# A change to a kernel

A Trainium2 kernel in raw Bass. Each change is traced through the code before it is run; then its result is given, and at the end why.

## The inputs

From the reference program:

~~~python
kernel_name = 'mk_flamingo_gated_d1_seqx_r4_a6e964'
~~~

The reference program's inputs, by name, type and shape:

~~~text
x: float32 [4, 512, 512]
ctx_1024: float32 [4, 512, 256]
g_xattn: float32 [1]
g_ffn: float32 [1]
L0_xattn_Wq: float32 [128, 256]
L0_xattn_bq: float32 [128]
L0_xattn_Wk: float32 [128, 256]
L0_xattn_bk: float32 [128]
L0_ffn_wg_router: float32 [32, 512]
L0_ffn_w_gate: float32 [32, 512, 352]
L0_ffn_w_up: float32 [32, 512, 352]
L0_ffn_w_down: float32 [32, 352, 512]
L0_ffn_ws_gate: float32 [512, 704]
L0_ffn_ws_up: float32 [512, 704]
L0_ffn_ws_down: float32 [704, 512]
~~~

## The kernel

This version passes the check below. Parts that the changes do not touch are left out, as marked.

~~~python
from contextlib import ExitStack
import concourse.bass as bass
from concourse import mybir
F32 = mybir.dt.float32
F32R = mybir.dt.float32r
BF16 = mybir.dt.bfloat16
I32 = mybir.dt.int32
ALU = mybir.AluOpType
ACT = mybir.ActivationFunctionType
AX = mybir.AxisListType.X
P = 128
EPS = 1e-5
TOPK = 6
GATE, UP, DOWN = range(3)
def gated_attention_moe(nc, x, ctx_in, g_xattn, g_ffn, Wq, bq, Wk, bk, wg_router, w_gate, w_up, w_down,
                        ws_gate, ws_up, ws_down, out):
    B, L, D = x.shape
    CX = ctx_in.shape[2]
    E, _, F = w_gate.shape
    T = B * L
    NT = T // P
    LT = L // P
    KD = D // P
    KC = CX // P
    KF = -(-F // P)
    FR = F - (KF - 1) * P
    HALVES = ws_gate.shape[1] // F
    CAP = 2 * (T * TOPK // E)
    NBLK = CAP // P
    MAIN = 4
    NCOL = NBLK + 1
    OTHERS = T // P
    ZERO_ROW = T
    NV = 6
    SH = NT * HALVES
    assert HALVES == 2 and LT == 4 and KD == 4 and D == 512 and NBLK == 6 and SH == E and E % 2 == 0
    xn_dram = nc.dram_tensor("xn_rows", (T + P, D), F32, kind="Internal").ap()
# ... lines 38 to 40 left out
    with ExitStack() as stack:
        def sb(name, shape, dt=F32):
            return stack.enter_context(nc.sbuf_tensor(name, shape, dt))
        def sem(name):
            return stack.enter_context(nc.semaphore(name))
        bank = [stack.enter_context(nc.psum_tensor(f"bank{i}", [P, 512], F32)) for i in range(8)]
        x_sb = sb("x_sb", [P, NT, D])
# ... lines 48 to 53 left out
        ones_bf = sb("ones_bf", [P, P], BF16)
        before = sb("before", [P, P], BF16)
# ... lines 56 to 67 left out
        def stage_a_memory():
            inner = ExitStack()
            def sa(name, shape, dt=F32):
                return inner.enter_context(nc.sbuf_tensor(name, shape, dt))
# ... lines 72 to 91 left out
        def stage_b_memory():
            inner = ExitStack()
            def sa(name, shape, dt=F32):
                return inner.enter_context(nc.sbuf_tensor(name, shape, dt))
# ... lines 96 to 120 left out
        inner_a, A = stage_a_memory()
# ... lines 122 to 124 left out
        inner_b, S = stage_b_memory()
# ... lines 126 to 132 left out
        tanh_done = sem("tanh_done")
        tp_psum = sem("tp_psum")
        tp_hi = sem("tp_hi")
        tp_lo = sem("tp_lo")
        qk_psum = sem("qk_psum")
        qk_hi = sem("qk_hi")
        qk_lo = sem("qk_lo")
        stat_link = sem("stat_link")
# ... lines 141 to 154 left out
        logit_link = sem("logit_link")
        logit_done = sem("logit_done")
# ... lines 157 to 203 left out
        REST = NBLK - MAIN
        TURNS = ["ctx0", "ctx1", "xn0", "x0", "x1", "x2", "att0", "xn1", "att1", "att2", "xn2", "att3", "xn3", "x3"]
        BACK = [t for t in TURNS if t[:2] == "xn"]
        FRONT = [t for t in TURNS if t not in BACK]
        UNITS = 2 + len(FRONT) + (B - 1) * len(TURNS) + len(BACK)
        class Round:
            def __init__(self, f, b):
                self.f, self.b = f, b
                self.turns = TURNS if f is not None and b is not None else FRONT if b is None else BACK
                if b is None:
                    self.base = 2
                elif f is None:
                    self.base = UNITS - len(BACK)
                else:
                    self.base = 2 + len(FRONT) + b * len(TURNS)
            def unit(self, name):
                k = self.turns.index(name)
                return self.base + k, k % 2 + (0 if self.f is not None else 3)
            def logits(self, lt):
                if self.f is not None:
                    return bank[2 + lt % 2][:, 0:2 * E]
                return bank[5][:, 2 * E * (lt % 2):2 * E * (lt % 2 + 1)]
        def shared_piece(n, p):
            f0 = n * F
            if p == DOWN:
                return ws_down[f0:f0 + F, :]
            return (ws_gate, ws_up)[p][:, f0:f0 + F]
        def expert_piece(e, p):
            return (w_gate, w_up, w_down)[p][bass.ds(e, 1), :, :].rearrange("a d f -> (a d) f")
        def main_added(eng):
            eng.wait_ge(added[0], 16 * (E * MAIN // 2))
            eng.wait_ge(added[1], 16 * (E * MAIN // 2))
        def most_rows(eng):
            eng.wait_ge(most_ready, 1)
            return eng.value_load(S["most_i"][0:1, 0:1], min_val=0, max_val=T)
        def rest_of_expert(eng, e, four, three):
            with eng.If(eng.value_load(S["rows_i"][0:1, bass.ds(e, 1)], min_val=0, max_val=T) > (MAIN - 1) * P):
                four()
            with eng.Else():
                three()
        def pass_event(eng, event, before, n=1):
            eng.wait_ge(event, before)
            eng.sem_inc(event, n)
        def main_experts(eng, expert, last_tables):
            last_tables(0)
            expert(0, 0, 2, lambda: last_tables(1))
            last_tables(2)
            expert(1, 1, 2, lambda: last_tables(3))
            last_tables(4)
            with eng.Fori(1, E // 2 - 1) as i:
                expert(2 * i, 0, 2)
                expert(2 * i + 1, 1, 2)
            expert(E - 2, 0, 1)
            expert(E - 1, 1, 0)
        def wait_last_tables(eng):
            def last_tables(k):
                if k == 4:
                    eng.wait_ge(tab_done, E // 4)
            return last_tables
# ... lines 263 to 266 left out
        @block.sync
        def _(sp):
            def load_ctx(b):
                sp.dma_start(A["ctx_sb"][:], ctx_rows[bass.ds(b * L, L), :].rearrange("(t p) c -> p t c", p=P)
                             ).then_inc(ctx_loaded, 16)
            def load_x(b):
                sp.dma_start(x_sb[:, b * LT:(b + 1) * LT, :],
                             x_rows[b * L:(b + 1) * L, :].rearrange("(t p) d -> p t d", p=P)).then_inc(x_in[b], 16)
            def load_raw(src, p, n):
                if isinstance(n, int) and n == 0:
                    pass
                else:
                    sp.wait_ge(w_ready, 3 * n - 2 + p)
                if p < DOWN:
                    sp.dma_start(raw[p][:], src.rearrange("(c p) f -> p c f", p=P)).then_inc(raw_in[p], 16)
                else:
                    sp.dma_start(raw[p][:, 0:KF - 1, :],
                                 src[0:(KF - 1) * P, :].rearrange("(c p) d -> p c d", p=P)).then_inc(raw_in[p], 16)
                    sp.dma_start(raw[p][0:FR, KF - 1, :], src[(KF - 1) * P:F, :]).then_inc(raw_in[p], 16)
            sp.dma_start(A["wqk"][:, 0, :], Wq).then_inc(wqk_loaded, 16)
            sp.dma_start(A["wqk"][:, 1, :], Wk).then_inc(wqk_loaded, 16)
# ... lines 288 to 302 left out
            first = Round(0, None)
            sp.wait_ge(tp_psum, first.unit("ctx1")[0] + 1)
            load_ctx(1)
            for p in range(3):
                load_raw(shared_piece(1, p), p, 1)
            def store_xn(b):
                for lt in range(LT):
                    sp.wait_ge(xn_done, b * LT + lt + 1)
                    sp.dma_start(xn_dram[bass.ds((b * LT + lt) * P, P), :], A["xn"][lt % 2][:]
                                 ).then_inc(xn_stored[lt % 2], 16)
            def store_and_load(b, more):
                if more:
                    sp.wait_ge(tp_psum, Round(b + 1, b).unit("ctx1")[0] + 1)
                    load_ctx(b + 2)
                store_xn(b)
            with sp.Fori(0, B - 2) as b:
                store_and_load(b, True)
            store_xn(B - 2)
            store_xn(B - 1)
            for p in range(3):
                load_raw(expert_piece(0, p), p, 2)
            def store_shared(t):
                sp.wait_ge(shared_added, t + 1)
                sp.dma_start(out_rows[bass.ds(t * P, P), :],
                             x_sb[:, bass.ds(t, 1), :].rearrange("p a d -> p (a d)")).then_inc(shared_stored, 16)
            with sp.Fori(0, NT - 1) as t:
                store_shared(t)
            load_raw(expert_piece(1, GATE), GATE, 3)
# ... lines 331 to 338 left out
                def load_whole(e):
                    for p in range(2):
                        sp.dma_start(raw[p][:], expert_piece(e, p).rearrange("(c p) f -> p c f", p=P)
                                     ).then_inc(o_w_in, 16)
                    src = expert_piece(e, DOWN)
                    sp.dma_start(raw[DOWN][:, 0:KF - 1, :],
                                 src[0:(KF - 1) * P, :].rearrange("(c p) d -> p c d", p=P)).then_inc(o_w_in, 16)
                    sp.dma_start(raw[DOWN][0:FR, KF - 1, :], src[(KF - 1) * P:F, :]).then_inc(o_w_in, 16)
# ... lines 347 to 352 left out
        def _(pool):
            for q in range(2):
                pool.memset(A["xn"][q][:], 0.0).then_inc(consts_done, 1)
            pool.memset(ident[:], 0.0).then_inc(consts_done, 1)
            pool.memset(ones_bf[:], 1.0).then_inc(consts_done, 1)
            pool.memset(A["minus_half"][:], -0.5).then_inc(consts_done, 1)
            pool.wait_ge(consts_done, 5)
# ... lines 360 to 399 left out
            def free_xg(X):
                pool.wait_ge(xT_psum, X - 1)
            def load_xg(X, par):
                pool.dma_start(S["xg"][par][:], xn_dram[bass.ds(X * P, P), :]).then_inc(xg_in[par], 16)
            pool.wait_ge(tp_lo, UNITS - len(BACK))
            for q in range(2):
                pool.wait_ge(xn_stored[q], 16 * 2)
                load_xg(q, q)
            for lt in range(LT):
                inv_std((B - 1) * (1 + LT) + 1 + lt, LT + lt, 1)
            pool.wait_ge(tp_lo, UNITS)
            for q in range(2):
                pool.wait_ge(xn_stored[q], 16 * (1 + NT // 2))
# ... lines 413 to 417 left out
            def index(r, k, e, j):
                pool.tensor_copy(S["add_idx"][k][:], S["add_tab"][:, bass.ds(e * NBLK + j, 1)])
                pool.tensor_copy(S["idx"][k][:], S["row_tab"][:, bass.ds(e * NBLK + j, 1)]).then_inc(idx_done, 1)
            def gather(r, k):
                pool.wait_ge(idx_done, r + 1)
                free_xg(NT + r)
                pool.nop(nofuse=True)
                pool.indirect_dma_start(out=S["xg"][k % 2][:], out_offset=None, in_=xn_dram,
                                        in_offset=bass.IndirectOffsetOnAxis(ap=S["idx"][k][:], axis=0)
                                        ).then_inc(xg_in[k % 2], 16)
            def load_block(e, q, j):
                index(MAIN * e + j, MAIN * q + j, e, j)
                gather(MAIN * e + j, MAIN * q + j)
            def scatter(e, q, j):
                k = MAIN * q + j
                pool.wait_ge(y_scaled, MAIN * e + j + 1)
                if isinstance(e, int) and e == 0 and j == 0:
                    pool.wait_ge(shared_stored, 16 * NT)
                else:
                    block_added(e, j - 1)
                pool.nop(nofuse=True)
                pool.indirect_dma_start(out=out_rows, in_=S["ys"][k % 2][:], in_offset=None,
                                        out_offset=bass.IndirectOffsetOnAxis(ap=S["add_idx"][k][:], axis=0),
                                        compute_op=ALU.add).then_inc(added[k % 2], 16)
            def block_added(e, j):
                pool.wait_ge(added[j % 2], 16 * ((MAIN // 2) * e + (j + 2) // 2))
            def pass_transfer(k, event):
                pool.nop(nofuse=True)
                pool.dma_start(S["unused"][0:1, k:k + 1], xn_dram[T:T + 1, 0:1]).then_inc(event, 16)
            def pool_expert(e, q, left, beside=lambda: None):
                def nxt(j):
                    if left:
                        load_block(e + 1, 1 - q, j)
                beside()
                def four():
                    load_block(e, q, 3)
                    scatter(e, q, 0)
                    for j in range(3):
                        nxt(j)
                        scatter(e, q, j + 1)
                def three():
                    pass_event(pool, idx_done, MAIN * e + 3)
                    pool.wait_ge(xg_in[1], 16 * (NT // 2 + (MAIN // 2) * e + 1))
                    pass_transfer(0, xg_in[1])
                    for j in range(3):
                        nxt(j)
                        scatter(e, q, j)
                    block_added(e, 2)
                    pass_transfer(1, added[1])
# ... lines 467 to 474 left out
            with pool.If(most_rows(pool) > MAIN * P):
                with pool.Fori(0, E) as e:
                    for j in range(REST):
# ... lines 478 to 488 left out
                        pool.indirect_dma_start(out=out_rows, in_=o_y[:], in_offset=None,
                                                out_offset=bass.IndirectOffsetOnAxis(ap=S["add_idx"][0][:], axis=0),
                                                compute_op=ALU.add).then_inc(o_added, 16)
                        pool.wait_ge(o_added, 16 * (q + 1))
        @block.scalar
        def _(act):
            def round_unit(u, par, dst, cols=512, shape=None):
                act.wait_ge(tp_psum, u + 1)
                src = bank[par][:, 0:cols]
                act.activation(dst, src if shape is None else shape(src), ACT.Copy).then_inc(tp_hi, 1)
            chunks = lambda v: v.rearrange("p (c t) -> p c t", t=P)
            round_unit(0, 0, A["wqkT"][0][:].rearrange("p a c d -> p (a c) d"), shape=chunks)
            round_unit(1, 1, A["routT"][:, :, 0, :], KD * E, lambda v: v.rearrange("p (c e) -> p c e", e=E))
            def weight_hi(n, slot, p, after_gu=None, after_down=None):
                act.wait_ge(raw_in[p], 16 * (n + 1) if p < DOWN else 32 * (n + 1))
                if p < DOWN and after_gu is not None:
                    act.wait_ge(gu_done, after_gu)
# ... lines 506 to 514 left out
            def do_silu(g):
                act.wait_ge(gu_done, g + 1)
                if not (isinstance(g, int) and g == 0):
                    act.wait_ge(h_done, g)
                act.activation(S["silu"][:], bank[1][:, 0:F], ACT.Silu).then_inc(silu_done, 1)
            def xT_hi_part(X, par):
                act.wait_ge(xT_psum, X + 1)
                act.activation(S["xT"][0][par][:], chunks(bank[0][:]), ACT.Copy).then_inc(xT_hi, 1)
            def act_round(f, b, n):
                R = Round(f, b)
                def turned(name, dst, shape=chunks):
                    if name in R.turns:
                        round_unit(*R.unit(name), dst, shape=shape)
                def ctx_hi(c):
                    turned(f"ctx{c}", A["ctxT"][0][:, c, :], None)
                def qk_hi_part(j):
                    if f is None:
                        return
                    act.wait_ge(qk_psum, 2 * f + j + 1)
                    act.activation(A["qkT"][0][:, j, :], bank[2 + j][:], ACT.Identity, bias=A["b_qk"][:, j:j + 1]
                                   ).then_inc(qk_hi, 1)
                def norm_x(lt):
                    if f is None:
                        return
                    act.wait_ge(rstd_done, (1 + LT) * f - (LT if not isinstance(f, int) or f else 0) + 1)
                    act.activation(A["xl"][:, lt, :], x_sb[:, bass.ds(f * LT + lt, 1), :].rearrange("p a d -> p (a d)"),
                                   ACT.Identity, bias=A["shift"][:, lt:lt + 1], scale=A["rstd"][:, lt:lt + 1]
                                   ).then_inc(xl_done, 1)
                def soft(mt):
                    if f is None:
                        return
                    act.wait_ge(max_done, f * LT + mt + 1)
                    if mt >= 2:
                        act.wait_ge(tp_psum, R.unit(f"att{mt - 2}")[0] + 1)
                    act.activation(A["prob"][mt % 2][:], bank[4 + mt % 2][:], ACT.Exp,
                                   bias=A["neg_max"][:, mt:mt + 1], accum_out=A["psum_row"][:, mt:mt + 1]
                                   ).then_inc(exp_done, 1)
                def norm_prob(mt):
                    if f is None:
                        return
                    act.wait_ge(recip_done, f * LT + mt + 1)
                    act.activation(A["prob"][mt % 2][:], A["prob"][mt % 2][:], ACT.Copy,
                                   scale=A["r_row"][:, mt:mt + 1]).then_inc(prob_done, 1)
                def norm_x2(lt):
                    if b is None:
                        return
                    act.wait_ge(rstd_done, b * (1 + LT) + 3 + lt - (1 if f is None else 0))
                    act.wait_ge(xn_stored[lt % 2], 16 * (1 + (LT // 2) * b + lt // 2))
                    act.activation(A["xn"][lt % 2][:], x_sb[:, bass.ds(b * LT + lt, 1), :].rearrange("p a d -> p (a d)"),
                                   ACT.Identity, bias=A["shift"][:, LT + lt:LT + lt + 1],
                                   scale=A["rstd"][:, LT + lt:LT + lt + 1]).then_inc(xn_done, 1)
                def route_exp(lt):
                    if b is None:
                        return
                    tile = b * LT + lt
                    act.wait_ge(top_done, tile + 1)
                    act.activation(expd[:, bass.ds(tile, 1), :].rearrange("p a e -> p (a e)"), A["logit"][:, lt, :],
                                   ACT.Exp, bias=A["neg_top"][:, lt:lt + 1], accum_out=denom[:, bass.ds(tile, 1)]
                                   ).then_inc(rexp_done, 1)
                def xn_hi(lt):
                    turned(f"xn{lt}", A["xnT"][0][lt % 2][:])
                def x_hi(lt):
                    turned(f"x{lt}", A["xlT"][0][:, lt, :, :])
                def att_hi(mt):
                    turned(f"att{mt}", A["attT"][0][:, :, mt * P:(mt + 1) * P])
                def weights(p):
                    if n is not None:
                        weight_hi(n, n, p)
# ... lines 583 to 623 left out
            act.wait_ge(small_loaded, 16 * 4)
            act.activation(tanh_g[:], g_raw[:], ACT.Tanh).then_inc(tanh_done, 1)
            act_round(0, None, 0)
            with act.Fori(0, B - 1) as b:
                act_round(b + 1, b, None)
            act_round(None, B - 1, 1)
            def hT_hi_part(g):
                act.wait_ge(hT_psum, g + 1)
                src = chunks(bank[3][:, 0:KF * P])
                act.activation(S["hT"][0][:, 0:KF - 1, :], src[:, 0:KF - 1, :], ACT.Copy).then_inc(hT_hi, 1)
                act.activation(S["hT"][0][0:FR, KF - 1, :], src[0:FR, KF - 1, :], ACT.Copy).then_inc(hT_hi, 1)
            def scale_y(e, j):
                act.wait_ge(down_done, SH + MAIN * e + j + 1)
                if not (isinstance(e, int) and e == 0 and j < 2):
                    act.wait_ge(added[j % 2], 16 * ((MAIN // 2) * e + j // 2))
                act.activation(S["ys"][j % 2][:], bank[4][:], ACT.Copy,
                               scale=S["w_tab"][:, bass.ds(e * NBLK + j, 1)]).then_inc(y_scaled, 1)
            act.wait_ge(tp_lo, UNITS)
            act.wait_ge(logit_psum, NT)
            def act_shared(i, last):
                for j in range(4):
                    g = 4 * i + j
                    if not (isinstance(i, int) and i == 0 and j == 0):
                        do_silu(g)
                    if j % 2 == 1:
                        xT_hi_part(2 * i + j // 2 + 1, (j // 2 + 1) % 2)
                    if last and j >= 2:
                        weight_hi(2, 0, j - 2, after_gu=SH - 1)
                    hT_hi_part(g)
                    if last and j == 3:
                        weight_hi(2, 0, DOWN, after_down=SH - 1)
# ... lines 655 to 661 left out
                def silu(e, j):
                    do_silu(SH + MAIN * e + j)
                def x_hi(e, j):
                    xT_hi_part(NT + MAIN * e + j, j % 2)
                def h_hi(e, j):
                    hT_hi_part(SH + MAIN * e + j)
                def weights(p):
                    if left:
                        weight_hi(e + 3, 1 - q, p, after_gu=SH + MAIN * e, after_down=SH + MAIN * e)
                def next_step_0():
                    if left:
                        h_hi(e + 1, 0)
                    if left == 2:
                        weight_hi(e + 4, q, 0, after_gu=SH + MAIN * (e + 1))
# ... lines 676 to 721 left out
            with act.If(most_rows(act) > MAIN * P):
                with act.Fori(0, E) as e:
                    for j in range(REST):
# ... lines 725 to 734 left out
                        act.activation(o_y[:], bank[4][:], ACT.Copy,
                                       scale=S["w_tab"][:, bass.ds(e * NBLK + MAIN + j, 1)]).then_inc(o_scaled, 1)
                act.wait_ge(o_scaled, REST * E)
        @block.vector
        def _(dve):
            chunks = lambda v: v.rearrange("p (c t) -> p c t", t=P)
            def rest_unit(u, par, hi, lo, cols=512, shape=None):
                dve.wait_ge(tp_hi, u + 1)
                src = bank[par][:, 0:cols]
                dve.tensor_tensor(lo, src if shape is None else shape(src), hi, ALU.subtract).then_inc(tp_lo, 1)
            rest_unit(0, 0, A["wqkT"][0][:].rearrange("p a c d -> p (a c) d"),
                      A["wqkT"][1][:].rearrange("p a c d -> p (a c) d"), shape=chunks)
            rest_unit(1, 1, A["routT"][:, :, 0, :], A["routT"][:, :, 1, :], KD * E,
                      lambda v: v.rearrange("p (c e) -> p c e", e=E))
            def weight_lo(n, slot, p):
                if p < DOWN:
                    dve.wait_ge(w_hi_done, 4 * n + p + 1)
                    dve.tensor_tensor(w_lo[slot][p][:], raw[p][:], w_hi[slot][p][:], ALU.subtract
                                      ).then_inc(w_ready, 1)
                else:
                    dve.wait_ge(w_hi_done, 4 * n + 4)
                    dve.tensor_tensor(w_lo[slot][p][:, 0:KF - 1, :], raw[p][:, 0:KF - 1, :],
                                      w_hi[slot][p][:, 0:KF - 1, :], ALU.subtract)
                    dve.tensor_tensor(w_lo[slot][p][0:FR, KF - 1, :], raw[p][0:FR, KF - 1, :],
                                      w_hi[slot][p][0:FR, KF - 1, :], ALU.subtract).then_inc(w_ready, 1)
            def make_h(g):
                dve.wait_ge(silu_done, g + 1)
                if not (isinstance(g, int) and g == 0):
                    dve.wait_ge(hT_psum, g)
                dve.tensor_tensor(S["h"][:], bank[2][:, 0:F], S["silu"][:], ALU.mult).then_inc(h_done, 1)
            def xT_lo_part(X, par):
                dve.wait_ge(xT_hi, X + 1)
                dve.tensor_tensor(S["xT"][1][par][:], chunks(bank[0][:]), S["xT"][0][par][:], ALU.subtract
                                  ).then_inc(xT_lo, 1)
            def dve_round(f, b, n):
                R = Round(f, b)
                def turned(name, hi, lo, shape=chunks):
                    if name in R.turns:
                        rest_unit(*R.unit(name), hi, lo, shape=shape)
                def ctx_lo(c):
                    turned(f"ctx{c}", A["ctxT"][0][:, c, :], A["ctxT"][1][:, c, :], None)
                def xn_lo(lt):
                    turned(f"xn{lt}", A["xnT"][0][lt % 2][:], A["xnT"][1][lt % 2][:])
                def x_lo(lt):
                    turned(f"x{lt}", A["xlT"][0][:, lt, :, :], A["xlT"][1][:, lt, :, :])
                def att_lo(mt):
                    turned(f"att{mt}", A["attT"][0][:, :, mt * P:(mt + 1) * P], A["attT"][1][:, :, mt * P:(mt + 1) * P])
                stats_before = (LT * f + LT * f - LT if not isinstance(f, int) or f else 0) if f is not None else None
                def stats_x():
                    if f is None:
                        return
                    for lt in range(LT):
                        dve.bn_stats(A["stats"][:, lt, :],
                                     x_sb[:, bass.ds(f * LT + lt, 1), :].rearrange("p a d -> p (a d)")
                                     ).then_inc(stat_link, 1)
                    dve.wait_ge(stat_link, stats_before + LT)
                    dve.nop(nofuse=True)
                    for lt in range(LT):
                        ins = dve.bn_aggr(A["mv"][:, lt, :], A["stats"][:, lt, :])
                    ins.then_inc(stats_done, 1)
                def qk_lo_part(j):
                    if f is None:
                        return
                    dve.wait_ge(qk_hi, 2 * f + j + 1)
                    dve.scalar_tensor_tensor(A["qkT"][1][:, j, :], bank[2 + j][:], A["b_qk"][:, j:j + 1],
                                             A["qkT"][0][:, j, :].bitcast(F32), ALU.add, ALU.subtract).then_inc(qk_lo, 1)
                def row_max(mt):
                    if f is None:
                        return
                    dve.wait_ge(energy_done, f * LT + mt + 1)
                    dve.tensor_reduce(A["neg_max"][:, mt:mt + 1], bank[4 + mt % 2][:], AX, ALU.max, negate=True
                                      ).then_inc(max_done, 1)
                def recip(mt):
                    if f is None:
                        return
                    dve.wait_ge(exp_done, f * LT + mt + 1)
                    dve.reciprocal(A["r_row"][:, mt:mt + 1], A["psum_row"][:, mt:mt + 1]).then_inc(recip_done, 1)
                def add_attended(lt):
                    if b is None:
                        return
                    tile = b * LT + lt
                    row = x_sb[:, bass.ds(tile, 1), :].rearrange("p a d -> p (a d)")
                    dve.wait_ge(attend_done, tile + 1)
                    dve.scalar_tensor_tensor(row, bank[6 + lt % 2][:], tanh_g[:, 0:1], row, ALU.mult, ALU.add
                                             ).then_inc(x2_done, 1)
                    dve.wait_ge(x2_done, tile + 1)
                    dve.nop(nofuse=True)
                    dve.bn_stats(A["stats"][:, LT + lt, :], row).then_inc(stat_link, 1)
                    dve.wait_ge(stat_link, LT * (b + 2) + LT * b + lt + 1 if f is not None else LT * B + LT * b + lt + 1)
                    dve.nop(nofuse=True)
                    dve.bn_aggr(A["mv"][:, LT + lt, :], A["stats"][:, LT + lt, :]).then_inc(stats_done, 1)
                def best(lt):
                    if b is None:
                        return
                    dve.wait_ge(logit_psum, b * LT + lt + 1)
                    ps = R.logits(lt)
                    dve.tensor_copy(A["logit_lo"][:], ps[:, E:2 * E]).then_inc(logit_link, 1)
                    dve.wait_ge(logit_link, b * LT + lt + 1)
                    dve.tensor_tensor(A["logit"][:, lt, :], ps[:, 0:E], A["logit_lo"][:], ALU.add).then_inc(logit_done, 1)
                    dve.wait_ge(logit_done, b * LT + lt + 1)
                    dve.nop(nofuse=True)
                    dve.max(A["top8"][:, lt, :], A["logit"][:, lt, :]).then_inc(top_link, 1)
                    dve.wait_ge(top_link, b * LT + lt + 1)
                    dve.nop(nofuse=True)
                    dve.max_index(A["top_at"][:, lt, :], A["top8"][:, lt, :], A["logit"][:, lt, :]
                                  ).then_inc(index_done, 1)
                    dve.tensor_scalar(A["neg_top"][:, lt:lt + 1], A["top8"][:, lt, 0:1], -1.0, None, ALU.mult
                                      ).then_inc(top_done, 1)
                def keep_top():
                    if b is None:
                        return
                    dve.wait_ge(index_done, (b + 1) * LT)
                    dve.tensor_copy(top_f[:, bass.ds(b * LT, LT), :], A["top_at"][:]).then_inc(top_kept, 1)
                def weights(p):
                    if n is not None:
                        weight_lo(n, n, p)
# ... lines 851 to 887 left out
                xn_lo(2)
                att_lo(3)
                best(2)
                xn_lo(3)
                x_lo(3)
                best(3)
                keep_top()
            dve.wait_ge(x_in[0], 16)
            dve_round(0, None, 0)
            for q in range(1, B):
                dve.wait_ge(x_in[q], 16)
            with dve.Fori(0, B - 1) as b:
                dve_round(b + 1, b, None)
            dve_round(None, B - 1, 1)
            step = [0]
            def link(ins):
                step[0] += 1
                ins.then_inc(route, 1)
                dve.wait_ge(route, step[0])
# ... lines 907 to 911 left out
            def hT_lo_part(g):
                dve.wait_ge(hT_hi, 2 * g + 2)
                src = chunks(bank[3][:, 0:KF * P])
                dve.tensor_tensor(S["hT"][1][:, 0:KF - 1, :], src[:, 0:KF - 1, :], S["hT"][0][:, 0:KF - 1, :],
                                  ALU.subtract)
                dve.tensor_tensor(S["hT"][1][0:FR, KF - 1, :], src[0:FR, KF - 1, :], S["hT"][0][0:FR, KF - 1, :],
                                  ALU.subtract).then_inc(hT_lo, 1)
            def add_shared(t):
                dve.wait_ge(down_done, 2 * t + 2)
                row = x_sb[:, bass.ds(t, 1), :].rearrange("p a d -> p (a d)")
                dve.scalar_tensor_tensor(row, bank[4][:], tanh_g[:, 1:2], row, ALU.mult, ALU.add
                                         ).then_inc(shared_added, 1)
# ... lines 924 to 940 left out
            def finish_tables(i):
# ... lines 942 to 956 left out
                dve.wait_ge(tab_link, 6 * i + 2)
                dve.tensor_tensor(S["u2"][:], S["u1"][:], tab[:, :, 5, 0:NBLK], ALU.add).then_inc(tab_link, 1)
                dve.wait_ge(tab_link, 6 * i + 4)
                dve.tensor_tensor(S["v2"][:], row, S["v1"][:], ALU.subtract).then_inc(tab_link, 1)
                flat = lambda v: v[:].rearrange("p e a -> p (e a)")
                cols = bass.ds(4 * NBLK * i, 4 * NBLK)
# ... lines 963 to 970 left out
            def mark_chosen(ks):
                iota_all = iota_e[:].rearrange("p (a e) -> p a e", a=1).to_broadcast([P, NT, E])
                for k in ks:
                    at_k = top_f[:, :, k:k + 1].to_broadcast([P, NT, E])
                    link(dve.tensor_tensor(S["mask" if k == 0 else "hit"][:], iota_all, at_k, ALU.is_equal))
                    if k:
                        link(dve.tensor_tensor(S["mask"][:], S["mask"][:], S["hit"][:], ALU.add))
                if TOPK - 1 in ks:
                    dve.tensor_copy(S["mask_bf"][:], S["mask"][:]).then_inc(mask_ready, 1)
            def weigh():
                link(dve.reciprocal(S["rz"][:], denom[:]))
                link(dve.tensor_tensor(S["score"][:], expd[:], over_e(S["rz"]), ALU.mult))
                link(dve.tensor_tensor(S["score"][:], S["score"][:], S["mask"][:], ALU.mult))
                link(dve.tensor_reduce(S["tsum"][:], S["score"][:], AX, ALU.add))
                link(dve.tensor_scalar(S["tsum"][:], S["tsum"][:], 1e-20, None, ALU.add))
                link(dve.reciprocal(S["trec"][:], S["tsum"][:]))
                link(dve.tensor_tensor(S["score"][:], S["score"][:], over_e(S["trec"]), ALU.mult))
            def split_weights():
                for part in range(3):
                    link(dve.tensor_copy(S["w3"][:, :, :, part], S["score"][:]))
                    if part < 2:
                        link(dve.tensor_tensor(S["score"][:], S["score"][:], S["w3"][:, :, :, part], ALU.subtract))
# ... lines 993 to 1040 left out
            def dve_last_tables(k):
                if k == 0:
                    finish_tables(E // 4 - 2)
                if k < 4:
                    table_values(E - 4 + k, k % 2, False)
                else:
                    finish_tables(E // 4 - 1)
            dve.wait_ge(most_ready, 1)
            def dve_expert(e, q, left, beside=lambda: None):
                def h(e, j):
                    make_h(SH + MAIN * e + j)
                def x_lo(e, j):
                    xT_lo_part(NT + MAIN * e + j, j % 2)
                def h_lo(e, j):
                    hT_lo_part(SH + MAIN * e + j)
                def weights(p):
                    if left:
                        weight_lo(e + 3, 1 - q, p)
                def next_step_0():
                    if left:
                        h_lo(e + 1, 0)
                    if left == 2:
                        weight_lo(e + 4, q, 0)
# ... lines 1064 to 1109 left out
        def _(pe):
            def product(ps, lhs, rhs, start, stop):
                pe.matmul(ps, lhs[0], rhs[0], start=start, stop=False)
                pe.matmul(ps, lhs[0], rhs[1], start=False, stop=False)
                return pe.matmul(ps, lhs[1], rhs[0], start=False, stop=stop)
            def unit_free(u):
                pe.wait_ge(tp_lo, u - 1)
            pe.wait_ge(consts_done, 6)
            pe.wait_ge(wqk_loaded, 16 * 3)
            for a in range(2):
                for c in range(KC):
                    ins = pe.transpose(bank[0][:, (a * KC + c) * P:(a * KC + c + 1) * P],
                                       A["wqk"][:, a, c * P:(c + 1) * P], ident[:])
            ins.then_inc(tp_psum, 1)
            for c in range(KD):
                ins = pe.transpose(bank[1][:, c * E:(c + 1) * E], A["rout"][:, c * P:(c + 1) * P], ident[0:E, 0:E])
            ins.then_inc(tp_psum, 1)
            def turn_x(X, par, count):
                pe.wait_ge(xg_in[par], 16 * count)
                if not (isinstance(X, int) and X == 0):
                    pe.wait_ge(xT_lo, X)
                for c in range(KD):
                    ins = pe.transpose(bank[0][:, c * P:(c + 1) * P], S["xg"][par][:, c * P:(c + 1) * P], ident[:])
                ins.then_inc(xT_psum, 1)
            def gate_up(n, slot, X, par):
                pe.wait_ge(xT_lo, X + 1)
                pe.wait_ge(w_ready, 3 * n + 2)
                for c in range(KD):
                    for s, parts in ((0, (w_hi, w_lo)), (1, (w_hi,))):
                        for w in parts:
                            for q in range(2):
                                first = c == 0 and s == 0 and w is w_hi
                                ins = pe.matmul(bank[1 + q][:, 0:F], S["xT"][s][par][:, c, :], w[slot][q][:, c, :],
                                                start=first, stop=c == KD - 1 and s == 1)
                ins.then_inc(gu_done, 1)
            def pe_round(f, b):
                R = Round(f, b)
                def turn(name, parts):
                    u, par = R.unit(name)
                    unit_free(u)
                    for k, part in enumerate(parts):
                        ins = pe.transpose(bank[par][:, k * P:(k + 1) * P], part, ident[:])
                    ins.then_inc(tp_psum, 1)
                def turn_ctx(c):
                    if f is None:
                        return
                    pe.wait_ge(ctx_loaded, 16 * (f + 1))
                    turn(f"ctx{c}", [A["ctx_sb"][:, t, c * P:(c + 1) * P] for t in range(LT)])
                def queries_keys():
                    if f is None:
                        return
                    pe.wait_ge(tp_lo, R.unit("ctx1")[0] + 1)
                    for a in range(2):
                        for c in range(KC):
                            ins = product(bank[2 + a][:], [A["wqkT"][s][:, a, c, :] for s in range(2)],
                                          [A["ctxT"][s][:, c, :] for s in range(2)], c == 0, c == KC - 1)
                        ins.then_inc(qk_psum, 1)
                def turn_x_rows(lt):
                    if f is None:
                        return
                    pe.wait_ge(xl_done, f * LT + lt + 1)
                    turn(f"x{lt}", [A["xl"][:, lt, c * P:(c + 1) * P] for c in range(KD)])
                def energy(mt):
                    if f is None:
                        return
                    if mt >= 2:
                        pe.wait_ge(exp_done, f * LT + mt - 1)
                    pe.wait_ge(qk_lo, 2 * f + 2)
                    product(bank[4 + mt % 2][:], [A["qkT"][s][:, 0, mt * P:(mt + 1) * P] for s in range(2)],
                            [A["qkT"][s][:, 1, :] for s in range(2)], True, True).then_inc(energy_done, 1)
                def turn_prob(mt):
                    if f is None:
                        return
                    pe.wait_ge(prob_done, f * LT + mt + 1)
                    turn(f"att{mt}", [A["prob"][mt % 2][:, c * P:(c + 1) * P] for c in range(KD)])
                def attend(lt):
                    if b is None:
                        return
                    if lt >= 2:
                        pe.wait_ge(x2_done, b * LT + lt - 1)
                    pe.wait_ge(tp_lo, R.base)
                    for c in range(KD):
                        ins = product(bank[6 + lt % 2][:], [A["xlT"][s][:, lt, c, :] for s in range(2)],
                                      [A["attT"][s][:, c, :] for s in range(2)], c == 0, c == KD - 1)
                    ins.then_inc(attend_done, 1)
                def turn_xn(lt):
                    if b is None:
                        return
                    pe.wait_ge(xn_done, b * LT + lt + 1)
                    if f is None and lt == 0:
                        pe.wait_ge(logit_done, b * LT)
                    turn(f"xn{lt}", [A["xn"][lt % 2][:, c * P:(c + 1) * P] for c in range(KD)])
                def logits(lt):
                    if b is None:
                        return
                    pe.wait_ge(tp_lo, R.unit(f"xn{lt}")[0] + 1)
                    if lt >= 2:
                        pe.wait_ge(logit_done, b * LT + lt - 1)
                    ps, rout = R.logits(lt), A["routT"]
                    for c in range(KD):
                        pe.matmul(ps[:, 0:2 * E], A["xnT"][0][lt % 2][:, c, :],
                                  rout[:, c, :, :].rearrange("p s e -> p (s e)"), start=c == 0, stop=True,
                                  skip_group_check=True)
                    for c in range(KD):
                        ins = pe.matmul(ps[:, 0:E], A["xnT"][1][lt % 2][:, c, :], rout[:, c, 0, :], start=False,
                                        stop=True, skip_group_check=True)
                    ins.then_inc(logit_psum, 1)
                turn_ctx(0)
                turn_ctx(1)
                attend(0)
                queries_keys()
                attend(1)
                if f is None:
# ... lines 1223 to 1254 left out
            def turn_h(g):
                pe.wait_ge(h_done, g + 1)
                if not (isinstance(g, int) and g == 0):
                    pe.wait_ge(hT_lo, g)
                for c in range(KF):
                    n = P if c < KF - 1 else FR
                    ins = pe.transpose(bank[3][0:n, c * P:(c + 1) * P], S["h"][:, c * P:c * P + n], ident[:])
                ins.then_inc(hT_psum, 1)
            def down(g, n, slot, start, stop):
                pe.wait_ge(hT_lo, g + 1)
                pe.wait_ge(w_ready, 3 * n + 3)
                for c in range(KF):
                    k = P if c < KF - 1 else FR
                    ins = product(bank[4][:], [S["hT"][s][0:k, c, :] for s in range(2)],
                                  [w[slot][DOWN][0:k, c, :] for w in (w_hi, w_lo)],
                                  start and c == 0, stop and c == KF - 1)
                ins.then_inc(down_done, 1)
            def fill_table(i, j, first=False):
                pe.wait_ge(vals_done, 4 * i + j + 1)
                if j == 0 and not first:
                    pe.wait_ge(tab_copied, i)
                W = NV * NCOL
                for t in range(NT):
                    ins = pe.matmul(bank[5][:, j * W:(j + 1) * W], S["onehot"][j % 2][:, t, :],
                                    S["vals"][j % 2][:, t, :, :].rearrange("p v a -> p (v a)"),
                                    start=t == 0, stop=t == NT - 1)
                ins.then_inc(tab_psum, 1)
            def rank_rows():
                pe.wait_ge(mask_ready, 1)
                pe.wait_ge(x2_done, NT)
                flat = S["mask_bf"][:].rearrange("p t e -> p (t e)")
                pe.matmul(bank[6][:], before[:], flat, start=True, stop=True)
                for d in range(1, NT):
                    pe.matmul(bank[6][:, d * E:], ones_bf[:], flat[:, 0:(NT - d) * E], start=False, stop=True,
                              skip_group_check=True)
                for t in range(NT):
                    ins = pe.matmul(bank[7][:, 0:E], ones_bf[:], flat[:, t * E:(t + 1) * E], start=t == 0, stop=t == NT - 1)
                ins.then_inc(ranked, 1)
            def pe_shared(i, first=False, second=False):
                for j in range(4):
                    g = 4 * i + j
                    half, t = j % 2, 2 * i + j // 2
                    if first and j == 0:
                        pe.wait_ge(tp_lo, UNITS)
                    if not (first and j < 2):
                        gate_up(half, half, t, (j // 2) % 2)
                    if half:
                        par = (j // 2 + 1) % 2
                        turn_x(t + 1, par, i + 1 + (j // 2 + 1) // 2)
                        if not (first and j == 1):
                            pe.wait_ge(shared_added, t)
                        down(g - 1, 0, 0, True, False)
                    elif not (first and j == 0):
                        down(g - 1, 1, 1, False, True)
                    turn_h(g)
                    if first:
                        if j == 2:
                            rank_rows()
                    elif j:
                        fill_table(i - 1, j - 1, second)
                    elif not second:
                        fill_table(i - 2, 3)
# ... lines 1317 to 1320 left out
            def pe_last_tables(k):
                i = E // 4 - 1
                if k == 0:
                    fill_table(i - 1, 3)
                else:
                    fill_table(i, k - 1)
            def pe_expert(e, q, left, beside=lambda: None):
                def gu(e, j, q):
                    gate_up(2 + e, q, NT + MAIN * e + j, j % 2)
                def x(e, j):
                    turn_x(NT + MAIN * e + j, j % 2, NT // 2 + (MAIN // 2) * e + 1 + j // 2)
                def dn(j):
                    if isinstance(e, int) and e == 0 and j == 0:
                        pe.wait_ge(shared_added, NT)
                    else:
                        pe.wait_ge(y_scaled, MAIN * e + j)
                    down(SH + MAIN * e + j, 2 + e, q, True, True)
                def h(e, j):
                    turn_h(SH + MAIN * e + j)
# ... lines 1340 to 1412 left out
_INS = ['x', 'ctx_1024', 'g_xattn', 'g_ffn', 'L0_xattn_Wq', 'L0_xattn_bq', 'L0_xattn_Wk', 'L0_xattn_bk',
        'L0_ffn_wg_router', 'L0_ffn_w_gate', 'L0_ffn_w_up', 'L0_ffn_w_down', 'L0_ffn_ws_gate', 'L0_ffn_ws_up',
        'L0_ffn_ws_down']
_OUT = ((4, 512, 512), 'float32')
def kernel(**inputs):
# ... lines 1418 to 1423 left out
    for name in _INS:
        a = _np.ascontiguousarray(inputs[name])
        arrays[f"in_{name}"] = a
        args.append(nc.dram_tensor(f"in_{name}", a.shape, _mybir.dt.from_np(a.dtype), kind="ExternalInput").ap())
    shape, dtype = _OUT
    out = nc.dram_tensor("out_0", shape, _mybir.dt.from_np(_np.dtype(dtype)), kind="ExternalOutput").ap()
# ... lines 1430 to 1433 left out
~~~

## The check

Each version is built for the chip and then run in the instruction-level simulator with its race detector on. The run must end, and the outputs must be finite and agree with the reference within bounds. A version can fail by a data race, a semaphore race, a deadlock, NaN or inf, wrong values, a read of memory that it has not written, or a refusal by the build. The simulator fills memory that was never written with NaN and refuses most reads of bytes that still belong to an earlier tile. The race detector takes semaphore waits and drains, with what follows from them, as order. Queue order serves between TensorE's matmuls and transposes, except in the row-tile case below; on another engine it does not order a compute instruction's write after an earlier compute instruction's read, whatever the distance. It also counts as data races, when nothing orders them, two engines on one PSUM bank and 32-partition quadrant, reads included; two matmuls from different row tiles of one tiling mode into one bank and quadrant; and two Pool instructions in which different Q7 cores both read or both write the same 16 partitions, the cores being counted from each operand's start partition. A wait on an engine's compute instruction covers its earlier compute instructions. Most reads of SBUF or PSUM bytes last written under another tensor's name are refused, padding included.

## Change 1, to the kernel above

~~~diff
--- before.py
+++ after.py
@@ -273,9 +273,7 @@
                 sp.dma_start(x_sb[:, b * LT:(b + 1) * LT, :],
                              x_rows[b * L:(b + 1) * L, :].rearrange("(t p) d -> p t d", p=P)).then_inc(x_in[b], 16)
             def load_raw(src, p, n):
-                if isinstance(n, int) and n == 0:
-                    pass
-                else:
+                if not (isinstance(n, int) and n == 0):
                     sp.wait_ge(w_ready, 3 * n - 2 + p)
                 if p < DOWN:
                     sp.dma_start(raw[p][:], src.rearrange("(c p) f -> p c f", p=P)).then_inc(raw_in[p], 16)
@@ -310,13 +308,10 @@
                     sp.wait_ge(xn_done, b * LT + lt + 1)
                     sp.dma_start(xn_dram[bass.ds((b * LT + lt) * P, P), :], A["xn"][lt % 2][:]
                                  ).then_inc(xn_stored[lt % 2], 16)
-            def store_and_load(b, more):
-                if more:
-                    sp.wait_ge(tp_psum, Round(b + 1, b).unit("ctx1")[0] + 1)
-                    load_ctx(b + 2)
+            with sp.Fori(0, B - 2) as b:
+                sp.wait_ge(tp_psum, Round(b + 1, b).unit("ctx1")[0] + 1)
+                load_ctx(b + 2)
                 store_xn(b)
-            with sp.Fori(0, B - 2) as b:
-                store_and_load(b, True)
             store_xn(B - 2)
             store_xn(B - 1)
             for p in range(3):
@@ -537,7 +532,8 @@
                     if f is None:
                         return
                     act.wait_ge(rstd_done, (1 + LT) * f - (LT if not isinstance(f, int) or f else 0) + 1)
-                    act.activation(A["xl"][:, lt, :], x_sb[:, bass.ds(f * LT + lt, 1), :].rearrange("p a d -> p (a d)"),
+                    act.activation(A["xl"][:, lt, :],
+                                   x_sb[:, bass.ds(f * LT + lt, 1), :].rearrange("p a d -> p (a d)"),
                                    ACT.Identity, bias=A["shift"][:, lt:lt + 1], scale=A["rstd"][:, lt:lt + 1]
                                    ).then_inc(xl_done, 1)
                 def soft(mt):
@@ -560,7 +556,8 @@
                         return
                     act.wait_ge(rstd_done, b * (1 + LT) + 3 + lt - (1 if f is None else 0))
                     act.wait_ge(xn_stored[lt % 2], 16 * (1 + (LT // 2) * b + lt // 2))
-                    act.activation(A["xn"][lt % 2][:], x_sb[:, bass.ds(b * LT + lt, 1), :].rearrange("p a d -> p (a d)"),
+                    act.activation(A["xn"][lt % 2][:],
+                                   x_sb[:, bass.ds(b * LT + lt, 1), :].rearrange("p a d -> p (a d)"),
                                    ACT.Identity, bias=A["shift"][:, LT + lt:LT + lt + 1],
                                    scale=A["rstd"][:, LT + lt:LT + lt + 1]).then_inc(xn_done, 1)
                 def route_exp(lt):
@@ -778,7 +775,8 @@
                 def x_lo(lt):
                     turned(f"x{lt}", A["xlT"][0][:, lt, :, :], A["xlT"][1][:, lt, :, :])
                 def att_lo(mt):
-                    turned(f"att{mt}", A["attT"][0][:, :, mt * P:(mt + 1) * P], A["attT"][1][:, :, mt * P:(mt + 1) * P])
+                    turned(f"att{mt}", A["attT"][0][:, :, mt * P:(mt + 1) * P],
+                           A["attT"][1][:, :, mt * P:(mt + 1) * P])
                 stats_before = (LT * f + LT * f - LT if not isinstance(f, int) or f else 0) if f is not None else None
                 def stats_x():
                     if f is None:
@@ -797,7 +795,8 @@
                         return
                     dve.wait_ge(qk_hi, 2 * f + j + 1)
                     dve.scalar_tensor_tensor(A["qkT"][1][:, j, :], bank[2 + j][:], A["b_qk"][:, j:j + 1],
-                                             A["qkT"][0][:, j, :].bitcast(F32), ALU.add, ALU.subtract).then_inc(qk_lo, 1)
+                                             A["qkT"][0][:, j, :].bitcast(F32), ALU.add, ALU.subtract
+                                             ).then_inc(qk_lo, 1)
                 def row_max(mt):
                     if f is None:
                         return
@@ -820,7 +819,8 @@
                     dve.wait_ge(x2_done, tile + 1)
                     dve.nop(nofuse=True)
                     dve.bn_stats(A["stats"][:, LT + lt, :], row).then_inc(stat_link, 1)
-                    dve.wait_ge(stat_link, LT * (b + 2) + LT * b + lt + 1 if f is not None else LT * B + LT * b + lt + 1)
+                    fronts = LT * (b + 2) if f is not None else LT * B
+                    dve.wait_ge(stat_link, fronts + LT * b + lt + 1)
                     dve.nop(nofuse=True)
                     dve.bn_aggr(A["mv"][:, LT + lt, :], A["stats"][:, LT + lt, :]).then_inc(stats_done, 1)
                 def best(lt):
@@ -830,7 +830,8 @@
                     ps = R.logits(lt)
                     dve.tensor_copy(A["logit_lo"][:], ps[:, E:2 * E]).then_inc(logit_link, 1)
                     dve.wait_ge(logit_link, b * LT + lt + 1)
-                    dve.tensor_tensor(A["logit"][:, lt, :], ps[:, 0:E], A["logit_lo"][:], ALU.add).then_inc(logit_done, 1)
+                    dve.tensor_tensor(A["logit"][:, lt, :], ps[:, 0:E], A["logit_lo"][:], ALU.add
+                                      ).then_inc(logit_done, 1)
                     dve.wait_ge(logit_done, b * LT + lt + 1)
                     dve.nop(nofuse=True)
                     dve.max(A["top8"][:, lt, :], A["logit"][:, lt, :]).then_inc(top_link, 1)
@@ -894,6 +895,7 @@
                 keep_top()
             dve.wait_ge(x_in[0], 16)
             dve_round(0, None, 0)
+            dve.wait_ge(tanh_done, 1)
             for q in range(1, B):
                 dve.wait_ge(x_in[q], 16)
             with dve.Fori(0, B - 1) as b:
@@ -1202,14 +1204,17 @@
                 def logits(lt):
                     if b is None:
                         return
-                    pe.wait_ge(tp_lo, R.unit(f"xn{lt}")[0] + 1)
-                    if lt >= 2:
+                    pe.wait_ge(tp_hi, R.unit(f"xn{lt}")[0] + 1)
+                    if f is None and lt >= 1:
+                        pe.wait_ge(logit_done, b * LT + lt)
+                    elif lt >= 2:
                         pe.wait_ge(logit_done, b * LT + lt - 1)
                     ps, rout = R.logits(lt), A["routT"]
                     for c in range(KD):
                         pe.matmul(ps[:, 0:2 * E], A["xnT"][0][lt % 2][:, c, :],
                                   rout[:, c, :, :].rearrange("p s e -> p (s e)"), start=c == 0, stop=True,
                                   skip_group_check=True)
+                    pe.wait_ge(tp_lo, R.unit(f"xn{lt}")[0] + 1)
                     for c in range(KD):
                         ins = pe.matmul(ps[:, 0:E], A["xnT"][1][lt % 2][:, c, :], rout[:, c, 0, :], start=False,
                                         stop=True, skip_group_check=True)
@@ -1288,7 +1293,8 @@
                     pe.matmul(bank[6][:, d * E:], ones_bf[:], flat[:, 0:(NT - d) * E], start=False, stop=True,
                               skip_group_check=True)
                 for t in range(NT):
-                    ins = pe.matmul(bank[7][:, 0:E], ones_bf[:], flat[:, t * E:(t + 1) * E], start=t == 0, stop=t == NT - 1)
+                    ins = pe.matmul(bank[7][:, 0:E], ones_bf[:], flat[:, t * E:(t + 1) * E],
+                                    start=t == 0, stop=t == NT - 1)
                 ins.then_inc(ranked, 1)
             def pe_shared(i, first=False, second=False):
                 for j in range(4):
~~~

### Trace

1. Hunks in order.
   - `load_raw`: `if/pass/else` becomes `if not`; `w_ready`, `raw_in`.
   - Sync: `store_and_load` is inlined in `sp.Fori(0, B - 2)`; `tp_psum`, `ctx_sb`, `xn_stored`.
   - `norm_x`, `norm_x2`, `att_lo`, `qk_lo_part`: line wraps.
   - `add_attended`: the wait value on `stat_link` goes through the name `fronts`.
   - `best`: a line wrap.
   - Vector: `dve.wait_ge(tanh_done, 1)` is added after `dve_round(0, None, 0)`.
   - `logits`: the first wait becomes `tp_hi`; the `logit_done` wait changes for `f is None`; the `tp_lo` wait moves between the two matmul loops. Buffers `xnT[0]`, `xnT[1]`, `routT`; banks 2, 3 and 5.
   - `rank_rows`: a line wrap.

2. `load_raw`. The wait is skipped only for a Python integer 0, before and after. For n=1, p=0 it is 3-2+0=1 in both. Equivalent.

3. Sync loop. B=4 (output 4x512x512), so b runs 0, 1. The helper was called only with `more=True`, so the body is the same: wait on `tp_psum`, `load_ctx(b + 2)`, `store_xn(b)`. For b=0 it loads context 2, for b=1 context 3. `store_xn(2)` and `store_xn(3)` follow as before. Nothing moved.

4. `fronts`. The old conditional expression covers the whole sum: `LT*(b+2)+LT*b+lt+1` or `LT*B+LT*b+lt+1`. The new one factors out the first term. Front case b=0, lt=0: 8+0+1=9. By then round 0 gave 4 and round 1's `stats_x` 4, plus this one: 9. Last round b=3, lt=3: 16+12+4=32, against 16 front statistics and 16 back ones. Equal.

5. `tanh_done`. `act.activation(tanh_g[:], ...).then_inc(tanh_done, 1)` runs before `act_round(0, None, 0)`. Its own wait is only on `small_loaded` at 64. Can the new Vector wait close a cycle? The Scalar instruction precedes everything in its round 0, its own wait is on loads, and the waits ahead of it on Scalar are for `tp_psum` of units 0 and 1, which the Tensor engine turns after waits on `consts_done` and `wqk_loaded` alone, so nothing of Vector's round 0 or later is needed for it. The increment is single and the value is 1, so no other increment meets the wait. The wait comes before the first read of `tanh_g` in `add_attended`, which needs `b` not None. It only adds order.

6. `logits`, hi operand. The first loop reads `A["xnT"][0][lt % 2]` and `routT`. Who writes `xnT[0]`? `xn_hi` through `round_unit`, whose activation does `.then_inc(tp_hi, 1)` after `wait_ge(tp_psum, u + 1)`. Units are issued in order on Scalar, one increment each, so `tp_hi >= u + 1` means that this unit's write is complete. `routT` parts 0 and 1 come from unit 1; part 1 is written by Vector with `tp_lo`. Is it ordered without the late `tp_lo` wait? `turn` calls `unit_free(u)`, `tp_lo >= u - 1`. The first back round has base 2+11=13 and xn0 is unit 15, so the Tensor engine waited for `tp_lo >= 14` before turning it; unit 1 is covered.

7. `logits`, lo operand. `xnT[1]` is written by `rest_unit` with `tp_lo`, and the second loop stands after `pe.wait_ge(tp_lo, R.unit(...)[0] + 1)`. Correct order. The first loop's overlap with Vector's `rest_unit` has Vector reading bank 0 or 1 and `xnT[0]`, while the Tensor engine reads `xnT[0]` and writes bank 2, 3 or 5. The shared bytes are only read and the banks differ; in the last round the turn banks are 3 and 4, against 5.

8. Reuse of `xnT[0][lt % 2]` by tile lt+2. Scalar writes it after `tp_psum` of a later turn on the Tensor queue. That queue's relative order is not altered, and the Trainium skill states that matmuls start and complete in program order. `xnT[1]` follows through `tp_hi`. Unchanged.

9. Bank 5, last round (`f is None`, b=3). Both halves are one bank, so `logits(lt)` must follow the read in `best(lt-1)`. The old code took this from `tp_lo` of xn(lt). New wait: `logit_done >= 12 + lt`. For lt=1 that is 13, for lt=3 it is 15. `best(k)` gives the increment 12+k+1, and it rides on the `tensor_tensor` that reads `ps[:, 0:E]`; the `tensor_copy` of the other half was awaited through `logit_link`. So 13 covers all of `best(0)`'s bank reads, and the clear of bits by `start=True` hits a half already consumed.
   For lt=0: `turn_xn(0)` waits `logit_done >= 12`. Energy's earlier use of bank 5 is read by `row_max` and then by `soft`; `soft` is on Scalar ahead of this round's `xn_hi(0)`, so `tp_hi` follows both reads, since `soft` waits on `max_done`.

10. Can the stronger `logit_done` wait hang? At lt=1 it needs `best(0)` before the Tensor engine goes on. The printed Vector tail has `best(2)` before `xn_lo(3)`, so for lt=3 the later `tp_lo` wait demands it anyway. For lt=1 and 2 the Vector order is left out. The old kernel met the race rule on bank 5 with only `tp_lo` of xn(lt) printed as a guard, which implies that `best(lt-1)` stood ahead of `xn_lo(lt)`. On that reading the new wait asks for nothing that was not already needed, and no cycle forms.

11. Banks 2 and 3, full rounds, lt=2 and 3. The guard is `logit_done >= b*LT + lt - 1`, so for lt=2, b=0 it is 1: `best(0)` has read bank 2. For lt=3 it is 2: `best(1)` has read bank 3. Kept by the `elif`.

12. Banks 2 and 3, full rounds, lt=0 and 1. Before, `tp_lo` of xn0 could order Vector's `qk_lo_part` read of banks 2 and 3. Now only `tp_hi` stands there. Is Vector's read still ordered? Scalar's own read (`qk_hi_part`) goes with Scalar's order. For Vector, `energy(mt)` on the Tensor queue waits `qk_lo >= 2 * f + 2`, which covers both banks, so any energy ahead of `logits(0)` closes this. The middle of `pe_round` is left out. `TURNS` puts att0 before xn1, and `turn_prob(0)` needs energy(0), so by xn1 the wait has been passed and `logits(1)` is closed. For `logits(0)` the printed lines leave its place open: xn0 stands before att0. Between xn0 and att0 come x0 to x2, so energy(0) could be on either side. No printed line shows a conflict.

13. Semaphore uses: `tp_hi` is incremented by Scalar alone, `logit_done` by Vector alone, and all waits are monotone thresholds. A second waiter does not make a semaphore race. The sums are unchanged: the same matmuls in the same order with the same start flags.

14. Weighing. The rewrites are equivalent, the tanh wait is harmless, and the last round's bank 5 gained the explicit wait that the earlier `tp_hi` needs. The riskiest access is the write of bank 2 by `logits(0)` in a full round against `qk_lo_part`; the line that closes it is `pe.wait_ge(qk_lo, 2 * f + 2)` in `energy`, provided it is issued earlier in the left-out part. If not, a bank conflict would be the failure. The forecast is a pass.

Verdict before the run: it passes the check (chance of passing: 82 in 100).

### Result

The version passed the check.

## Why change 1 passed

A near version failed with a data race:

~~~text
PsumBankConflict: PSUM bank conflict (core 0): PE WRITE(bank5) and the earlier DVE READ(bank5) both use PSUM bank 5, partitions 0-31, and nothing orders them: the earlier instruction is DVE instruction #244 and engine PE is only synchronized with DVE instructions through #239.
Prior Instruction I-3254 : DVE TensorTensor wait:S[logit_link]>=13 out=[dt.float32@logit_set:[[128, 128], [1, 32]]] in=[dt.float32@bank5_set:[[512, 128], [1, 32]], dt.float32@logit_lo_set:[[32, 128], [1, 32]]] op=AluOpType.add  update:S[logit_done]++1
[cut]
~~~

From that version to this one:

~~~diff
--- before.py
+++ after.py
@@ -776,5 +776,6 @@
                     turned(f"x{lt}", A["xlT"][0][:, lt, :, :], A["xlT"][1][:, lt, :, :])
                 def att_lo(mt):
-                    turned(f"att{mt}", A["attT"][0][:, :, mt * P:(mt + 1) * P], A["attT"][1][:, :, mt * P:(mt + 1) * P])
+                    turned(f"att{mt}", A["attT"][0][:, :, mt * P:(mt + 1) * P],
+                           A["attT"][1][:, :, mt * P:(mt + 1) * P])
                 stats_before = (LT * f + LT * f - LT if not isinstance(f, int) or f else 0) if f is not None else None
                 def stats_x():
@@ -1205,5 +1206,7 @@
                         return
                     pe.wait_ge(tp_hi, R.unit(f"xn{lt}")[0] + 1)
-                    if lt >= 2:
+                    if f is None and lt >= 1:
+                        pe.wait_ge(logit_done, b * LT + lt)
+                    elif lt >= 2:
                         pe.wait_ge(logit_done, b * LT + lt - 1)
                     ps, rout = R.logits(lt), A["routT"]
~~~

The place that could most easily have broken is the last round, where `f is None` and every `logits(lt)` uses one bank: `bank[5][:, 2 * E * (lt % 2):2 * E * (lt % 2 + 1)]`. Two column halves do not separate the engines. By the stated check and the PSUM page, one bank and quadrant is the unit, so the Tensor engine must wait until `best(lt-1)` has read it.

The first kernel got this order from `pe.wait_ge(tp_lo, ...)` ahead of the first matmul. `tp_lo` is raised by Vector, and a wait covers that engine's earlier instructions. `tp_hi` is raised by Scalar and need not cover Vector's latest read.

The near version already waited on `tp_hi` but had only `if lt >= 2`. Its message names a Vector add waiting on `logit_link` >= 13. Since `b * LT + lt + 1` is 13 at b=3, lt=0, this is `best(0)` of the last round. The Tensor engine was ordered only through Vector #239, not #244; the write is likely `logits(1)`, which had no `logit_done` wait there.

The added `pe.wait_ge(logit_done, b * LT + lt)` asks for 13 at lt=1. The increment that meets it rides on the very add named, and `best` awaited its other bank read through `logit_link`.

On a chip. No chip run of this version is shown, and a pass in the simulator leaves that open.

The trace in hindsight. Step 9 decided it, and its values 13 and 15 recount correctly.

Step 6 is false in its numbers: "base 2+11=13 and xn0 is unit 15". `FRONT` has 10 names (14 turns less 4), so the base is 12, xn0 is unit 14, and `unit_free` waits for `tp_lo` >= 13. Its conclusion about unit 1 stands.

Step 10 inferred the Vector order for lt=1 and 2, whose lines are left out, from the first kernel's pass, and step 12 left `logits(0)` against `qk_lo_part` open for the same reason. The pass settles both for the checker: no hang and no bank conflict there.

To carry over. When a wait moves from one engine's semaphore to another's, list what the old wait also ordered on its engine. Here that was Vector's reads of a PSUM bank whose halves two tiles share.
